# A change to a kernel

A Trainium2 kernel in raw Bass. Each change is traced through the code before it is run; then its result is given, and at the end why.

## The inputs

From the reference program:

~~~python
kernel_name = 'mk_macaron_d2_jaxref_r8_67fc8e'
~~~

The reference program's inputs, by name, type and shape:

~~~text
L0_attn_x: float32 [4, 1024, 128]
L0_attn_W_k: float32 [128, 128]
L0_attn_W_v: float32 [128, 128]
L0_attn_W_o: float32 [128, 128]
L0_ffn_w1: float32 [128, 512]
L0_ffn_b1: float32 [512]
L0_ffn_w2: float32 [512, 128]
L0_ffn_b2: float32 [128]
L1_attn_ln_gamma: float32 [128]
L1_attn_ln_beta: float32 [128]
L1_attn_w_qkv: float32 [3072, 128]
L1_attn_w_out: float32 [128, 1024]
L1_attn_b_out: float32 [128]
L1_ffn_wqkv: float32 [2, 128, 1536]
L1_ffn_q_scale: float32 [2, 64]
L1_ffn_k_scale: float32 [2, 64]
L1_ffn_wo: float32 [2, 512, 128]
L1_ffn_ln_g: float32 [2, 128]
L1_ffn_ln_b: float32 [2, 128]
L1_ffn_w1: float32 [2, 128, 682]
L1_ffn_b1: float32 [2, 682]
L1_ffn_w2: float32 [2, 341, 128]
L1_ffn_b2: float32 [2, 128]
~~~

## The kernel

This version passes the check below. Parts that the changes do not touch are left out, as marked.

~~~python
from contextlib import ExitStack
import concourse.bass as bass
from concourse import mybir
import numpy as np
F32 = mybir.dt.float32
F32R = mybir.dt.float32r
BF16 = mybir.dt.bfloat16
ALU = mybir.AluOpType
ACT = mybir.ActivationFunctionType
AX = mybir.AxisListType
P = 128
B, S = 4, 1024
TPB = S // P
NT = B * TPB
# ... lines 15 to 18 left out
def semaphores(nc, stack, first=100):
    made = []
    def sem(name):
        made.append(stack.enter_context(nc.semaphore(name, num=first + len(made))))
        return made[-1]
    def clear():
        nc.all_engine_barrier(sems_to_clear=range(first, first + len(made)))
    return sem, clear
def row_statistics(nc, c, twice=False):
    with ExitStack() as st:
        sem, clear = semaphores(nc, st, first=200)
# ... lines 30 to 61 left out
def normalise(dve, c, t, dst):
    return dve.tensor_scalar(dst, c.X[:, t, :], c.moments[:, t, 0:1], c.rstd[:, bass.ds(t, 1)], ALU.subtract, ALU.mult)
def gelu_ffn(nc, c, w1_d, b1_d, w2_d, b2_d):
# ... lines 65 to 69 left out
    with ExitStack() as st:
        def sb(name, shape, dt=F32):
            return st.enter_context(nc.sbuf_tensor(c.fresh(name), shape, dt))
# ... lines 73 to 100 left out
        with nc.Block() as block:
            @block.gpsimd
            def _(pool):
# ... lines 104 to 107 left out
                with pool.Fori(0, STEPS) as i:
                    pool.wait_ge(x_ready, i + 1)
                    pool.tensor_tensor(x_b2[:], c.X[:, bass.ds(i * G, G), :], bias, ALU.add).then_inc(x_b2_ready, 1)
            @block.vector
            def _(dve):
# ... lines 113 to 118 left out
                def sums(i):
                    dve.wait_ge(down_ready, i + 1)
                    dve.wait_ge(x_b2_ready, i + 1)
                    dve.scalar_tensor_tensor(c.X[:, bass.ds(i * G, G), :].rearrange("p g e -> p (g e)"), down[:, 0, :], 0.5,
                                             x_b2[:].rearrange("p g e -> p (g e)"),
                                             ALU.mult, ALU.add).then_inc(x_ready, 1)
# ... lines 125 to 128 left out
                with dve.Fori(0, STEPS - 2) as i:
# ... lines 130 to 136 left out
            def _(pe):
# ... lines 138 to 161 left out
                with pe.Fori(0, STEPS - 1) as i:
# ... lines 163 to 165 left out
            def _(act):
# ... lines 167 to 169 left out
                with act.Fori(0, STEPS) as i:
# ... lines 171 to 176 left out
def distance_attention(nc, c, wk_d, wv_d, wo_d, rep_d, sel_d, masks_d):
    HEADS, D = 16, 8
    SCALE = float(np.float32(1) / np.sqrt(np.float32(D)))
    GROUP = 4
    UNITS = B * HEADS // GROUP
    JOBS = TPB * GROUP
    AHEAD = 6
    VALUES = {GROUP * t + 5 + 2 * half + (t + half == 0): (t, half) for t in range(TPB) for half in range(2)}
    SIDES = {8: (0, 0), 12: (0, 1), 20: (1, 0), 24: (1, 1)}
    with ExitStack() as st:
        def sb(name, shape, dt=F32):
            return st.enter_context(nc.sbuf_tensor(c.fresh(name), shape, dt))
# ... lines 189 to 200 left out
        v = [sb(f"v{k}", [P, TPB, GROUP, 32]) for k in range(2)]
        bias = [sb(f"bias{k}", [P, TPB, GROUP]) for k in range(2)]
        e = [sb(f"e{r}", [P, S]) for r in range(2 * GROUP)]
        oT = sb("oT", [P, S])
        inv = sb("inv", [P, TPB, GROUP])
        ctx_all = sb("ctx_all", [P, NT, P])
        flat = "p a n -> p (a n)"
        with ExitStack() as st2:
            sem, clear = semaphores(nc, st2, first=150)
# ... lines 210 to 223 left out
            wo = st2.enter_context(nc.sbuf_tensor(c.fresh("wo"), [P, P], F32))
# ... lines 225 to 227 left out
            with nc.Block() as block:
                @block.sync
                def _(sp):
                    sp.dma_start(wk[:], wk_d).then_inc(loaded, 16)
                    sp.dma_start(wv[:], wv_d).then_inc(loaded, 16)
                    sp.dma_start(wo[:], wo_d).then_inc(loaded, 16)
# ... lines 234 to 236 left out
            with nc.Block() as block:
# ... lines 238 to 245 left out
                def _(pe):
                    pe.wait_ge(loaded, 80)
                    pe.matmul(c.slots[2][:, 0, 0:P], wv[:], wk[:], start=True, stop=True).then_inc(cross_ready, 1)
                    for b in range(B):
                        if b:
                            pe.wait_ge(q_out, b)
                        for t in range(TPB):
                            m = pe.matmul(c.slots[0][:, t // 4, (t % 4) * P:(t % 4 + 1) * P],
                                          xT[:, (b * TPB + t) * P:(b * TPB + t + 1) * P], wk[:], start=True, stop=True)
# ... lines 255 to 257 left out
                        for half in range(2):
                            m = pe.matmul(c.slots[1][:, half, :], wk[:], xT[:, b * S + half * 512:b * S + half * 512 + 512],
                                          start=True, stop=True)
                        m.then_inc(qT_ready, 1)
                        if b == 0:
                            pe.wait_ge(merged_ready, 1)
                            pe.matmul(c.slots[3][:, 0, 0:P], merged[:], wo[:], start=True, stop=True).then_inc(eff_ready, 1)
                @block.scalar
                def _(act):
                    for b in range(B):
                        act.wait_ge(q_ready, b + 1)
                        act.activation(q_all[:, b * TPB:(b + 1) * TPB, :, :].rearrange("p t h d -> p (t h d)"),
# ... lines 270 to 273 left out
                def _(dve):
# ... lines 275 to 280 left out
                    for b in range(B):
                        tiles = slice(b * TPB, (b + 1) * TPB)
                        rows = q_all[:, tiles, :, :].rearrange("p t h d -> p (t h d)")
# ... lines 284 to 288 left out
                        dve.tensor_reduce(bias_all[:, tiles, :].rearrange("p t h -> p (t h)"),
                                          sq[:].rearrange("p (g d) -> p g d", d=D), AX.X, ALU.add).then_inc(norm_ready, 1)
# ... lines 291 to 293 left out
        with ExitStack() as st2:
            sem, clear = semaphores(nc, st2)
            w_loaded = sem("w_loaded")
            p_ready = sem("p_ready")
            step_dve = sem("step_dve")
            p_out = sem("p_out")
# ... lines 300 to 308 left out
            with nc.Block() as block:
                @block.sync
                def _(sp):
                    def load(u, k):
                        sp.dma_start(rep[k][:], rep_d[bass.ds(u % 4, 1)].rearrange("a p c m -> (a p) c m")).then_inc(w_loaded, 16)
                        sp.dma_start(sel[k][:], sel_d[bass.ds(u % 4, 1)].rearrange("a p c m -> (a p) c m")).then_inc(w_loaded, 16)
                    load(0, 0)
                    with sp.Fori(0, UNITS // 2) as i:
                        for k in range(2):
                            sp.wait_ge(p_ready, 4 * i + 2 * k + 2)
                            load(2 * i + k + 1, 1 - k)
                @block.gpsimd
                def _(pool):
                    def rows(u, k):
                        tiles = bass.ds((u // 4 % B) * TPB, TPB)
                        pool.tensor_copy(v[k][:, :, :, 0:D], q_all[:, tiles, bass.ds(u % 4 * GROUP, GROUP), :]).then_inc(v_ready, 1)
                        pool.tensor_copy(bias[k][:], bias_all[:, tiles, bass.ds(u % 4 * GROUP, GROUP)]).then_inc(v_ready, 1)
                    rows(0, 0)
                    with pool.Fori(0, UNITS // 2) as i:
# ... lines 328 to 331 left out
                def _(pe):
                    def sides(u, k, p, half):
                        if p == 0 and half == 0:
                            pe.wait_ge(w_loaded, 32 * u + 32)
                        pe.wait_ge(p_out, 2 * u + p + 1)
                        cols = (u // 4 % B) * S
                        pe.matmul(c.slots[2][:, half, :], rep[k][:, p, :], xT[:, bass.ds(cols + half * 512, 512)],
                                  start=True, stop=False)
                        m = pe.matmul(c.slots[2][:, half, :], sel[k][:, p, :], sqT[:, bass.ds(cols + half * 512, 512)],
                                      start=False, stop=True)
                        if half == 1:
                            m.then_inc(p_ready, 1)
                    def scores(u, k, n):
                        t, j = n % JOBS // GROUP, n % GROUP
                        if n % JOBS in (0, 2):
                            pe.wait_ge(sides_ready, 2 * (u + n // JOBS) + n % JOBS // 2 + 2)
                        pe.wait_ge(e_ready, JOBS * u + n + 1)
                        for half in range(2):
                            m = pe.matmul(c.slots[n % 2][:, half, :], keys[k][j][:, t * P:(t + 1) * P],
                                          query[k][j // 2][:, half * 512:half * 512 + 512], start=True, stop=True)
                        m.then_inc(s_ready, 1)
                    def values(u, k, t, half):
                        pe.wait_ge(e_ready, JOBS * u + 2 + GROUP * t + GROUP)
                        if t == 0 and half == 0:
                            pe.wait_ge(v_ready, 2 * u + 2)
                            pe.wait_ge(ctx_ready, u + 1)
                        for j in range(GROUP):
                            m = pe.matmul(c.slots[3][32 * j:32 * j + 32, half, :], v[k][:, t, j, :],
                                          e[GROUP * (t % 2) + j][:, half * 512:half * 512 + 512],
                                          start=(t == 0), stop=(t == TPB - 1), skip_group_check=True)
                        if t == TPB - 1 and half == 1:
                            m.then_inc(o_ready, 1)
                    def turn(u):
                        pe.wait_ge(o_out, u + 1)
                        for t in range(TPB):
# ... lines 367 to 369 left out
                    for p in range(2):
                        for half in range(2):
                            sides(0, 0, p, half)
                    for n in range(AHEAD):
                        scores(0, 0, n)
                    with pe.Fori(0, UNITS // 2) as i:
                        for k in range(2):
                            u = 2 * i + k
                            for n in range(AHEAD, JOBS + AHEAD):
                                scores(u, k if n < JOBS else 1 - k, n)
# ... lines 380 to 385 left out
                def _(act):
# ... lines 387 to 397 left out
                    with act.Fori(0, UNITS // 2) as i:
# ... lines 399 to 402 left out
                def _(dve):
                    OWN = 5
                    def sides(u, k, p):
# ... lines 406 to 408 left out
                        dve.wait_ge(p_ready, 2 * u + p + 1)
# ... lines 410 to 416 left out
                        for r in (32, 96):
                            dve.scalar_tensor_tensor(quarter[r:r + 32, :], slot[r:r + 32, :], masks[r:r + 32, 6:7],
                                                     quarter[r:r + 32, :].bitcast(F32), ALU.mult, ALU.subtract)\
                               .then_inc(step_dve if r == 32 else p_out, 1)
                        dve.wait_ge(step_dve, own + 3)
                        for j in range(2):
                            m = dve.tensor_scalar(keys[k][2 * p + j][:], key_parts[:].bitcast(F32), masks[:, 2 * j:2 * j + 1],
                                                  masks[:, 2 * j + 1:2 * j + 2], ALU.mult, ALU.add)
                            m.then_inc(step_dve if j == 0 else sides_ready, 1)
                    dve.sem_inc(p_out, 1)
# ... lines 427 to 430 left out
                    with dve.Fori(0, UNITS // 2) as i:
                        for k in range(2):
# ... lines 433 to 441 left out
                            dst = ctx_all[:, bass.ds((u // 4) * TPB, TPB), bass.ds(u % 4 * 32, 32)]
                            dve.tensor_tensor(dst.rearrange("p t (j d) -> p t j d", d=D), rows[:, :, :, 0:D],
                                              inv[:].unsqueeze(3).broadcast_to([P, TPB, GROUP, D]), ALU.mult).then_inc(ctx_ready, 1)
            clear()
        with ExitStack() as st2:
# ... lines 447 to 449 left out
            y_ready = sem("y_ready")
# ... lines 451 to 453 left out
            with nc.Block() as block:
                @block.tensor
                def _(pe):
                    for i in range(NT // G + 1):
# ... lines 458 to 463 left out
                        if i >= 1:
# ... lines 465 to 470 left out
                            m.then_inc(y_ready, 1)
                @block.scalar
                def _(act):
                    for i in range(NT // G):
                        act.wait_ge(turned, i + 1)
                        if i >= 2:
                            act.wait_ge(y_ready, i - 1)
                        act.activation(cT[i % 2], c.slots[i % 2][:, 0, :], ACT.Copy).then_inc(cT_ready, 1)
                @block.vector
                def _(dve):
                    for i in range(NT // G):
                        xs = c.X[:, i * G:(i + 1) * G, :].rearrange("p t d -> p (t d)")
                        dve.wait_ge(y_ready, i + 1)
                        dve.tensor_tensor(xs, c.slots[2 + i % 2][:, 0, :], xs, ALU.add).then_inc(x_ready, 1)
            clear()
def local_layers(nc, c, d):
    HEADS, D, WIN = 8, 64, 64
    PAIRS = HEADS // 2
# ... lines 489 to 502 left out
    with ExitStack() as st:
        def sb(name, shape, dt=F32):
            return st.enter_context(nc.sbuf_tensor(c.fresh(name), shape, dt))
# ... lines 506 to 508 left out
        w_o = sb("w_o", [P, PAIRS, P])
# ... lines 510 to 514 left out
        tables = sb("tables", [P, TPB, 2, 2, D])
# ... lines 516 to 529 left out
        qT = sb("qT", [P, G, PAIRS, P])
        kz = sb("kz", [P, PAIRS, 2, WIN + W])
# ... lines 532 to 538 left out
        attnT = sb("attnT", [P, G, PAIRS, P])
# ... lines 540 to 550 left out
        with ExitStack() as st2:
# ... lines 552 to 556 left out
            with nc.Block() as block:
# ... lines 558 to 563 left out
                def _(dve):
                    dve.memset(kz[:, 2:PAIRS], 0.0).then_inc(zeroed, 1)
# ... lines 566 to 614 left out
        y_ready = sem("y_ready")
# ... lines 616 to 633 left out
        def layer(depth):
            with nc.Block() as block:
                @block.sync
                def _(sp):
                    at = bass.ds(depth, 1)
# ... lines 639 to 646 left out
                def _(pool):
                    def before_projections(u):
                        if u is not FIRST:
                            pool.wait_ge(t1_ready, u)
                        pool.tensor_copy(hs[:], H[:, bass.ds(u % STEPS * G, G), :]).then_inc(hs_ready, 1)
                        if u is not FIRST:
                            pool.wait_ge(v_ready, G * u)
                        pool.tensor_tensor(hT[:, 0:1], hT[:, W:W + 1], flags[:, bass.ds(u % 2, 1)], ALU.mult)\
                            .then_inc(hT_edge, 1)
                    def rotated(u, j):
                        pool.wait_ge(turn_ready, 3 * (G * u + j) + 3)
                        pool.tensor_tensor(rot[:, j, :, :].rearrange(flat), cosine[j % 2][:], sine[j % 2][:], ALU.add)\
# ... lines 659 to 663 left out
                    with pool.Fori(0, STEPS) as i:
# ... lines 665 to 669 left out
                        pool.tensor_tensor(h1_b2[:], h1[:], b2[:].unsqueeze(1).broadcast_to([P, G, P]),
                                           ALU.add).then_inc(h1_b2_ready, 1)
                @block.tensor
                def _(pe):
# ... lines 674 to 683 left out
                    def qk(u, j):
# ... lines 685 to 691 left out
                        for half in range(2):
                            m = pe.matmul(slot(f"qk{j}")[:, half, :], hT[:, j * P:(j + 1) * P],
                                          w_qk[:, half * 512:half * 512 + 512], start=True, stop=True)
# ... lines 695 to 700 left out
                    def attention(i):
                        for j in range(G):
# ... lines 703 to 706 left out
                            elif j == 2:
# ... lines 708 to 711 left out
                            for s in range(2 * PAIRS):
                                m = pe.transpose(slot(job)[:, s // PAIRS, (s % PAIRS) * P:(s % PAIRS + 1) * P],
                                                 rot[:, j, 2 * s:2 * s + 2, :].rearrange("p h d -> p (h d)"), c.ident[:])
                            m.then_inc(tq_ready, 1)
                        for j in range(G):
                            job = f"s{j}"
                            evacuated(i, j)
                            for bank in range(2):
                                mask = band[:, 1, :] if j else band[:, bass.ds(i % 2, 1), :].rearrange("p a n -> p (a n)")
                                pe.matmul(slot(job)[:, bank, :], c.ident_bf[:], mask, start=True, stop=False,
                                          skip_group_check=True)
                                for p in range(2 * bank, 2 * bank + 2):
                                    heads = slot(job)[:, bank, (p % 2) * 256:(p % 2) * 256 + 256].rearrange("q (h k) -> q h k", k=P)
# ... lines 725 to 749 left out
                        for j in range(G):
                            pe.wait_ge(attn_ready, G * i + j + 1)
                            for s in range(PAIRS):
                                m = pe.transpose(slot(f"o{j}")[:, 1, s * P:(s + 1) * P], attn[:, j, s * P:(s + 1) * P], c.ident[:])
                            m.then_inc(ot_ready, 1)
                        for j in range(G):
                            pe.wait_ge(attnT_ready, G * i + j + 1)
                            for s in range(PAIRS):
                                m = pe.matmul(slot(f"o{j}")[:, 0, 0:P], attnT[:, j, s, :], w_o[:, s, :],
                                              start=(s == 0), stop=(s == PAIRS - 1))
                            m.then_inc(y_ready, 1)
# ... lines 761 to 803 left out
                    with pe.Fori(0, STEPS) as i:
# ... lines 805 to 821 left out
                def _(act):
                    act.dma_start(tables[:], c.const["angles"]).then_inc(tables_loaded, 16)
                    act.dma_start(scales[:], d["scales"][bass.ds(depth, 1)].rearrange("a p x y n -> (a p) x y n"))\
# ... lines 825 to 899 left out
                    with act.Fori(0, STEPS) as i:
# ... lines 901 to 917 left out
                def _(dve):
# ... lines 919 to 922 left out
                    def rotate(u, j):
                        qk = slot(f"qk{j}")[:].rearrange("p a (h d) -> p a h d", d=D)
                        place = bass.ds(u % 2 * G + j, 1)
# ... lines 926 to 935 left out
                        dve.tensor_reduce(norm2[:, j, :], sq[j % 2][:].rearrange("p (h d) -> p h d", d=D), AX.X, ALU.add)\
# ... lines 937 to 948 left out
                    def attention(i):
# ... lines 950 to 956 left out
                        for j in range(G):
                            scores = slot(f"s{j}")[:].rearrange("p a (h k) -> p (a h) k", k=P)
                            dve.wait_ge(s_ready, G * i + j + 2)
                            dve.tensor_reduce(top[:, j, :], scores, AX.X, ALU.max).then_inc(top_ready, 1)
# ... lines 961 to 963 left out
                            dve.tensor_tensor(prob[:, j, LONE:HEADS, :], scores[:, LONE:HEADS, :], top[:, j, LONE:HEADS]
                                              .unsqueeze(2).broadcast_to([P, HEADS - LONE, P]), ALU.subtract).then_inc(others_ready, 1)
                        rotate(i + 1, 0)
                        for j in range(G):
                            dve.wait_ge(exp_ready, EXPS * (G * i + j + 1))
                            dve.tensor_reduce(total[:, j, LONE:HEADS], prob[:, j, LONE:HEADS, :], AX.X, ALU.add).then_inc(total_ready, 1)
# ... lines 970 to 978 left out
                        for j in range(G):
                            dve.wait_ge(y_ready, G * i + j + 1)
                            dve.tensor_tensor(h1[:, j, :], slot(f"o{j}")[:, 0, 0:P],
                                              H[:, bass.ds(i * G + j, 1), :].rearrange(flat), ALU.add).then_inc(h1_ready, 1)
                    def t2(i):
                        dve.tensor_tensor(h1T[64:P, 0:1], h1T[64:P, W:W + 1], flags[64:P, bass.ds(i % 2, 1)], ALU.mult)\
# ... lines 985 to 996 left out
                    def hidden(i):
                        for k in range(CH):
                            dve.wait_ge(gate_ready, CH * i + k + 1)
                            dve.scalar_tensor_tensor(hid[k], slot(f"up{k}")[:, 0, :], small[:, 2 + k:3 + k], gate[k],
                                                     ALU.add, ALU.mult).then_inc(hid_ready, 1)
                    def out(i):
                        dve.wait_ge(down_ready, i + 1)
                        dve.wait_ge(h1_b2_ready, i + 1)
                        dve.tensor_tensor(H[:, bass.ds(i * G, G), :].rearrange(flat), slot("down")[:, 0, :],
                                          h1_b2[:].rearrange(flat), ALU.add).then_inc(layer_out, 1)
# ... lines 1007 to 1010 left out
                    dve.tensor_tensor(tables[:].rearrange("p t x y d -> p t (x y d)"), tables[:].rearrange("p t x y d -> p t (x y d)"),
                                      scales[:].rearrange("p x y d -> p (x y d)").unsqueeze(1).broadcast_to([P, TPB, 4 * D]),
# ... lines 1013 to 1020 left out
                    with dve.Fori(0, STEPS) as i:
# ... lines 1022 to 1036 left out
        with nc.Fori(0, 2) as depth:
            layer(depth)
        with ExitStack() as st2:
            sem, clear = semaphores(nc, st2, first=200)
            x_ready = sem("x_ready")
            with nc.Block() as block:
                @block.vector
                def _(dve):
                    for b in range(B):
                        tiles = slice(b * TPB, (b + 1) * TPB)
                        xs = c.X[:, tiles, :].rearrange(flat)
                        dve.scalar_tensor_tensor(xs, H[:, tiles, :].rearrange(flat), 0.5, xs, ALU.mult, ALU.add).then_inc(x_ready, 1)
# ... lines 1049 to 1064 left out
                        dve.wait_ge(turned, i - 1)
                    for j in range(G):
                        normalise(dve, c, i * G + j, xn[:, i % 2, j, :]).then_inc(xn_ready, 1)
            @block.tensor
            def _(pe):
                for i in range(STEPS):
                    pe.wait_ge(xn_ready, G * (i + 1))
                    if i >= 2:
                        pe.wait_ge(columns_ready, i - 1)
                    for j in range(G):
                        m = pe.transpose(c.slots[i % 2][:, 0, j * P:(j + 1) * P], xn[:, i % 2, j, :], c.ident[:])
                    m.then_inc(turned, 1)
            @block.scalar
            def _(act):
                if loaded:
                    act.wait_ge(*loaded)
                for i in range(STEPS):
                    act.wait_ge(turned, i + 1)
                    out = dst[:, i * G * P:(i + 1) * G * P]
                    if gain is None:
                        act.activation(out, c.slots[i % 2][:, 0, :], ACT.Copy).then_inc(columns_ready, 1)
                    else:
                        act.activation(out, c.slots[i % 2][:, 0, :], ACT.Identity, bias=shift,
                                       scale=gain).then_inc(columns_ready, 1)
        clear()
def causal_attention(nc, c, gain_d, shift_d, w_d, wo_d, bias_d):
    HEADS, D = 16, 64
# ... lines 1092 to 1113 stand in the diff
        def sb(name, shape, dt=F32):
            return st.enter_context(nc.sbuf_tensor(c.fresh(name), shape, dt))
        gain = sb("gain", [P, 1])
        shift = sb("shift", [P, 1])
# ... lines 1118 to 1124 stand in the diff
        key = [sb(f"key{k}", [P, S]) for k in range(2)]
        v = [sb(f"v{k}", [P, TPB, P]) for k in range(2)]
        xv = sb("x_batch", [P, S])
        e = [[sb(f"e{r}{h}", [P, S]) for h in range(2)] for r in range(RING)]
        eT = [[sb(f"eT{r}{h}", [P, S]) for h in range(2)] for r in range(RING)]
        nmax = sb("nmax", [P, TICKS, 2])
        total = sb("total", [P, TICKS, 2])
        inv = sb("inv", [P, TICKS, 2])
        oT = sb("oT", [P, S])
        turn = c.slots[2]
        o = c.slots[3]
        with ExitStack() as st2:
            sem, clear = semaphores(nc, st2, first=150)
            loaded = sem("loaded")
            with nc.Block() as block:
                @block.sync
                def _(sp):
                    sp.dma_start(gain[:], gain_d).then_inc(loaded, 16)
                    sp.dma_start(shift[:], shift_d).then_inc(loaded, 16)
                    sp.dma_start(bias[:], bias_d).then_inc(loaded, 16)
                    sp.dma_start(corner_f[:], c.const["corner"].rearrange("p a b n -> p (a b n)")).then_inc(loaded, 16)
            normalised_columns(nc, c, xT, gain[:], shift[:], twice=True, loaded=(loaded, 64))
            clear()
        sem, clear = semaphores(nc, st)
        w_loaded = sem("w_loaded")
        wo_loaded = sem("wo_loaded")
        corner_ready = sem("corner_ready")
        bias_added = sem("bias_added")
        p_ready = sem("p_ready")
        p_out = sem("p_out")
        xv_ready = sem("xv_ready")
        s_ready = sem("s_ready")
        copied = sem("copied")
        e_ready = sem("e_ready")
        inv_ready = sem("inv_ready")
        inv_seen = sem("inv_seen")
        scaled = sem("scaled")
        turned = [sem("turned_bank0"), sem("turned_bank1")]
        eT_out = [sem("eT_bank0_dve"), sem("eT_bank1_act")]
        o_ready = sem("o_ready")
        oT_ready = sem("oT_ready")
        y_ready = sem("y_ready")
        x_ready = sem("x_ready")
        def earlier(u, k, n):
            return (u, k, n) if n >= 0 else (u - 1, 1 - k, n + TICKS)
        def over_units(engine, unit):
            unit(0, 0, first=True)
            unit(1, 1)
            with engine.Fori(0, UNITS // 2 - 2) as i:
                unit(2 * i + 2, 0)
                unit(2 * i + 3, 1)
            unit(UNITS - 2, 0)
            unit(UNITS - 1, 1, last=True)
        with nc.Block() as block:
            @block.sync
# ... lines 1180 to 1202 stand in the diff
                                      start=True, stop=True)
                    else:
                        for t in range(4):
# ... lines 1206 to 1215 stand in the diff
                    for bank in range(edge + 1):
                        lo, hi = bank * 512, min((i + 1) * P, bank * 512 + 512)
                        for h in range(2):
                            rows = slice(64 * h, 64 * h + 64)
                            pe.matmul(c.slots[h][:, bank, 0:hi - lo], q[k][rows, i * P:(i + 1) * P], key[k][rows, lo:hi],
                                      start=True, stop=True)
                    at = i % 4 * P
                    for part in range(2):
                        for h in range(2):
                            rows = slice(64 * h, 64 * h + 64)
                            m = pe.matmul(c.slots[h][:, edge, at:at + P], corner[rows, 0, part, :], corner[rows, 1, part, :],
                                          start=False, stop=(part == 1), skip_group_check=True)
                            if part == 1:
                                m.then_inc(s_ready, 1)
                def transpose(u, n, h, first):
                    pe.wait_ge(scaled, 2 * TICKS * u + 2 * n + h + 1)
                    for bank, at, tiles in pieces(n, h):
                        if not (first and bank_uses(n, h, bank) == 0):
                            pe.wait_ge(eT_out[bank], chunks(u, n, h, bank))
                        for t in range(tiles):
                            m = pe.transpose(turn[:, bank, t * P:(t + 1) * P], e[n % RING][h][:, (at + t) * P:(at + t + 1) * P],
                                             c.ident[:])
# ... lines 1238 to 1287 stand in the diff
                    if n - T_LAG < TICKS:
# ... lines 1289 to 1295 stand in the diff
                    for bank, at, tiles in pieces(n, h):
                        if bank == 0:
                            dve.wait_ge(turned[0], chunks(u, n, h, 0) + 1)
                            dve.tensor_copy(eT[n % RING][h][:, at * P:(at + tiles) * P], turn[:, 0, 0:tiles * P])\
                               .then_inc(eT_out[0], 1)
                def copy_out(u, n, h):
                    cols = (tile_of(n) + 1) * P
                    dve.wait_ge(s_ready, 2 * TICKS * u + 2 * n + h + 1)
                    dve.tensor_scalar(e[n % RING][h][:, 0:cols], c.slots[h][:].rearrange(flat)[:, 0:cols], -1.0, None,
                                      ALU.mult, ALU.min, accum_out=nmax[:, n, h:h + 1]).then_inc(copied, 1)
                def inverse(u, n):
                    dve.wait_ge(e_ready, 2 * TICKS * u + 2 * n + 2)
                    dve.reciprocal(inv[:, n, :], total[:, n, :]).then_inc(inv_ready, 1)
                def gather(u, half):
                    bank = 1 - half
                    dve.wait_ge(o_ready, 2 * u + half + 1)
                    dve.tensor_copy(oT[:, bank * 512:bank * 512 + 512], o[:, bank, :]).then_inc(oT_ready, 1)
                def add(u, half):
                    bank = 1 - half
                    dve.wait_ge(y_ready, 2 * u + half + 1)
                    xs = c.X[:, bass.ds((u // PAIRS) * TPB + 4 * bank, 4), :].rearrange("p t d -> p (t d)")
                    dve.tensor_tensor(xs, o[:, bank, :], xs, ALU.add).then_inc(x_ready, 1)
                def unit(u, k, first=False, last=False):
# ... lines 1319 to 1324 stand in the diff
                            ui, ki, ni = earlier(u, k, n - 1)
                            inverse(ui, ni)
                        copy_out(u, n, 0)
# ... lines 1328 to 1351 stand in the diff
                def project_out(u, m, k):
                    act.wait_ge(p_ready, 6 * u + m + 1)
                    slot = c.slots[m % 2][:, 1, :]
                    cols = slice(m % 2 * HALF, (m % 2 + 1) * HALF)
                    if m < 2:
                        act.activation(q[k][:, cols], slot, ACT.Copy, scale=D ** -0.5).then_inc(p_out, 1)
                    elif m < 4:
                        act.activation(key[k][:, cols], slot, ACT.Copy).then_inc(p_out, 1)
                    else:
                        act.activation(v[k][:, 4 * (m - 4):4 * (m - 3), :].rearrange("p t d -> p (t d)"), slot,
                                       ACT.Copy).then_inc(p_out, 1)
                def evacuate(u, n, h):
                    for bank, at, tiles in pieces(n, h):
                        if bank == 1:
                            act.wait_ge(turned[1], chunks(u, n, h, 1) + 1)
                            act.activation(eT[n % RING][h][:, at * P:(at + tiles) * P], turn[:, 1, 0:tiles * P],
                                           ACT.Copy).then_inc(eT_out[1], 1)
                def exp(u, n, h):
                    part = e[n % RING][h][:, 0:(tile_of(n) + 1) * P]
                    act.wait_ge(copied, 2 * TICKS * u + 2 * n + h + 1)
                    act.activation(part, part, ACT.Exp, bias=nmax[:, n, h:h + 1], scale=-1.0,
                                   accum_out=total[:, n, h:h + 1]).then_inc(e_ready, 1)
                def unit(u, k, first=False, last=False):
                    for n in range(TICKS):
                        turns = n - T_LAG >= 0 or not first
                        ut, kt, nt = earlier(u, k, n - T_LAG)
# ... lines 1378 to 1389 stand in the diff
                    project_out(0, m, 0)
                over_units(act, unit)
                u = UNITS - 1
                for n in range(TICKS - T_LAG, TICKS):
                    evacuate(u, n, 0)
                    evacuate(u, n, 1)
            @block.gpsimd
            def _(pool):
                def scale(u, n, h):
                    part = e[n % RING][h][:, 0:(tile_of(n) + 1) * P]
                    if h == 0:
                        pool.wait_ge(inv_ready, TICKS * u + n + 1)
                        pool.sem_inc(inv_seen, 1)
                    pool.tensor_scalar(part, part, inv[:, n, h:h + 1], 1.0, ALU.mult, ALU.mult).then_inc(scaled, 1)
                def unit(u, k, first=False, last=False):
                    for n in range(TICKS):
                        scale(u, n, 0)
                        scale(u, n, 1)
                        if n == 0 and not last:
                            pool.wait_ge(p_ready, 6 * u + 6)
                            pool.tensor_copy(xv[:], xT[:, bass.ds(((u + 1) // PAIRS) * S, S)]).then_inc(xv_ready, 1)
                wide = bias[:].rearrange("p (t d) -> p t d", t=1).broadcast_to([P, NT, P])
                pool.tensor_tensor(c.X[:], c.X[:], wide, ALU.add).then_inc(bias_added, 1)
                over_units(pool, unit)
        clear()
def host_constants():
# ... lines 1416 to 1426 left out
    D, WIN = 64, 64
    half = np.arange(0, D, 2, dtype=np.float32)
    inv_freq = np.float32(1) / np.float32(10000) ** (half / np.float32(D))
    t = np.arange(S, dtype=np.float32)
    freqs = (t[:, None] * inv_freq[None, :]).astype(np.float64)
    growth = ((half + 0.4 * D) / (1.4 * D)).astype(np.float64)[None, :] ** ((t - S // 2) / (WIN // 2)).astype(np.float64)[:, None]
    both = [np.stack([8 * f * growth, f / growth], axis=1) for f in (np.cos(freqs), np.sin(freqs))]
    angles = np.stack([np.concatenate([both[0], both[0]], axis=2), np.concatenate([-both[1], both[1]], axis=2)], axis=1)
    angles = angles.astype(np.float32).reshape(TPB, P, 2, 2, D).transpose(1, 0, 2, 3, 4)
# ... lines 1436 to 1439 left out
    first = inside & (second | (place >= WIN))
    band = np.stack([np.tile(np.where(m, np.float32(0), np.float32(BIG)), (1, 4)) for m in (first, inside)], axis=1)
# ... lines 1442 to 1480 left out
def open_ctx(nc, st, const):
# ... lines 1482 to 1491 left out
    c.second = st.enter_context(nc.sbuf_tensor("second", [P, NT], F32))
# ... lines 1493 to 1500 left out
def causal_layout(w_qkv, w_out):
    return np.ascontiguousarray(w_qkv.reshape(3, 8, P, P).transpose(1, 3, 0, 2)), np.ascontiguousarray(w_out.T.reshape(8, P, P))
# ... lines 1503 to 1507 left out
def local_layout(wqkv, q_scale, k_scale, wo, ln_g, ln_b, w1, b1, w2, b2):
    n, hid, chunks = wqkv.shape[0], w2.shape[1], 3
    half = np.zeros((n, P, 2, chunks * P), w1.dtype)
    half[:, :, 0, :hid], half[:, :, 1, :hid] = w1[:, :, :hid], w1[:, :, hid:]
    bias = np.zeros((n, 2, chunks * P), b1.dtype)
    bias[:, 0, :hid], bias[:, 1, :hid] = b1[:, :hid], b1[:, hid:]
    down = np.zeros((n, chunks * P, P), w2.dtype)
    down[:, :hid] = w2
    small = np.concatenate([ln_g[:, None], ln_b[:, None], bias.reshape(n, 2 * chunks, P)], axis=1).transpose(0, 2, 1)
    qk = np.stack([q_scale, k_scale], axis=1)
    scales = np.stack([qk, np.concatenate([qk[:, :, 32:], qk[:, :, :32]], axis=2)], axis=1)
    return {
        "w_qk": np.ascontiguousarray(wqkv[:, :, :1024]),
        "w_v": np.ascontiguousarray(wqkv[:, :, 1024:]),
        "w_o": np.ascontiguousarray(wo.reshape(n, 4, P, P).transpose(0, 2, 1, 3)),
        "w1": half.reshape(n, P, 2, chunks, P),
        "w2": np.ascontiguousarray(down.reshape(n, chunks, P, P).transpose(0, 2, 1, 3)),
# ... lines 1525 to 1540 left out
def kernel(**inputs):
# ... lines 1542 to 1547 left out
    names = ["wqkv", "q_scale", "k_scale", "wo", "ln_g", "ln_b", "w1", "b1", "w2", "b2"]
# ... lines 1549 to 1567 left out
~~~

## The check

Each version is built for the chip and then run in the instruction-level simulator with its race detector on. The run must end, and the outputs must be finite and agree with the reference within bounds. A version can fail by a data race, a semaphore race, a deadlock, NaN or inf, wrong values, a read of memory that it has not written, or a refusal by the build. The simulator fills memory that was never written with NaN and refuses most reads of bytes that still belong to an earlier tile.

## Change 1, to the kernel above

~~~diff
--- before.py
+++ after.py
@@ -1092,22 +1092,22 @@
     PAIRS = HEADS // 2
     UNITS = B * PAIRS
     TICKS = TPB
-    WIDE = TICKS // 2
-    USES = 3 * WIDE
+    TILES = (7, 0, 6, 1, 5, 2, 4, 3)
+    USES = 12
     RING = 4
     T_LAG, V_LAG = 2, 3
-    PROJECT = {4: (0, 1), 5: (2, 3), 6: (4, 5)}
+    PROJECT = {1: (0, 1), 3: (2, 3), 5: (4, 5)}
     HALF = S // 2
     flat = "p a n -> p (a n)"
     def tile_of(n):
-        return TPB - 1 - n
+        return TILES[n]
+    def wide(n):
+        return tile_of(n) >= 4
     def pieces(n, h):
         tiles = tile_of(n) + 1
-        return [(0, 0, 4), (1, 4, tiles - 4)] if n < WIDE else [(h, 0, tiles)]
+        return [(0, 0, 4), (1, 4, tiles - 4)] if wide(n) else [(h, 0, tiles)]
     def bank_uses(n, h, bank):
-        if n < WIDE:
-            return 2 * n + h
-        return 2 * WIDE + n - WIDE
+        return sum(1 for m in range(TICKS) for g in range(2) if (m, g) < (n, h) for piece in pieces(m, g) if piece[0] == bank)
     def chunks(u, n, h, bank):
         return USES * u + bank_uses(n, h, bank)
     with ExitStack() as st:
@@ -1118,7 +1118,7 @@
         bias = sb("bias", [P, P])
         xT = sb("xT", [P, NT * P])
         w = sb("w_qkv", [P, 3, P])
-        wo = sb("w_out", [P, P])
+        wo = [sb(f"w_out{k}", [P, P]) for k in range(2)]
         corner_f = sb("corner_f", [P, 4 * P])
         corner = sb("corner", [P, 2, 2, P], BF16)
         q = [sb(f"q{k}", [P, S]) for k in range(2)]
@@ -1180,23 +1180,26 @@
             def _(sp):
                 def load_w(u):
                     sp.dma_start(w[:], w_d[bass.ds(u % PAIRS, 1)].rearrange("a p c e -> (a p) c e")).then_inc(w_loaded, 16)
-                def load_wo(u):
-                    sp.dma_start(wo[:], wo_d[bass.ds(u % PAIRS, 1)].rearrange("a p e -> (a p) e")).then_inc(wo_loaded, 16)
+                def load_wo(u, k):
+                    sp.dma_start(wo[k][:], wo_d[bass.ds(u % PAIRS, 1)].rearrange("a p e -> (a p) e")).then_inc(wo_loaded, 16)
+                def unit(u, k, first=False, last=False):
+                    if not last:
+                        sp.wait_ge(p_ready, 6 * u + 6)
+                        load_w(u + 1)
+                        if not first:
+                            sp.wait_ge(y_ready, 2 * u)
+                        load_wo(u + 1, 1 - k)
                 sp.dma_start(w[:], w_d[0]).then_inc(w_loaded, 16)
-                sp.dma_start(wo[:], wo_d[0]).then_inc(wo_loaded, 16)
-                with sp.Fori(0, UNITS - 1) as u:
-                    sp.wait_ge(p_ready, 6 * u + 6)
-                    load_w(u + 1)
-                    sp.wait_ge(y_ready, 2 * u + 2)
-                    load_wo(u + 1)
+                sp.dma_start(wo[0][:], wo_d[0]).then_inc(wo_loaded, 16)
+                over_units(sp, unit)
             @block.tensor
             def _(pe):
-                def project(u, m):
+                def project(u, m, first=False):
                     if m == 0:
                         pe.wait_ge(w_loaded, 16 * u + 16)
                         pe.wait_ge(xv_ready, u + 1)
-                    if m >= 2:
-                        pe.wait_ge(p_out, 6 * u + m - 1)
+                    if m >= 2 and first:
+                        pe.wait_ge(p_out, m - 1)
                     out = c.slots[m % 2][:, 1, :]
                     if m < 4:
                         j = pe.matmul(out, w[:, m // 2, :], xv[:, m % 2 * HALF:(m % 2 + 1) * HALF],
@@ -1206,10 +1209,12 @@
                             at = (4 * (m - 4) + t) * P
                             j = pe.matmul(out[:, t * P:(t + 1) * P], xv[:, at:at + P], w[:, 2, :], start=True, stop=True)
                     j.then_inc(p_ready, 1)
-                def scores(u, k, n, first):
+                def scores(u, k, n, first, last):
                     i = tile_of(n)
                     if n == 0:
                         pe.wait_ge(p_out, 6 * u + 6)
+                    elif n - 1 in PROJECT and not last:
+                        pe.wait_ge(p_out, 6 * u + 6 + PROJECT[n - 1][-1] + 1)
                     if not (first and n == 0):
                         pe.wait_ge(copied, 2 * TICKS * u + 2 * n)
                     edge = i // 4
@@ -1238,50 +1243,50 @@
                         m.then_inc(turned[bank], 1)
                 def values(u, k, n, first):
                     i = tile_of(n)
-                    if n in (0, WIDE) and not first:
+                    if n in (0, 1) and not first:
                         pe.wait_ge(x_ready, 2 * u - (n == 0))
                     for bank in range(2):
-                        pe.wait_ge(eT_out[bank], chunks(u, n, 1 if n < WIDE else bank, bank) + 1)
+                        pe.wait_ge(eT_out[bank], chunks(u, n, 1 if wide(n) else bank, bank) + 1)
                     for t in range(i + 1):
                         for h in range(2):
                             m = pe.matmul(o[64 * h:64 * h + 64, i // 4, (i % 4) * P:(i % 4 + 1) * P],
                                           v[k][:, t, 64 * h:64 * h + 64], eT[n % RING][h][:, t * P:(t + 1) * P],
                                           start=(t == 0), stop=(t == i), skip_group_check=True)
-                    if i % 4 == 0:
+                    if i in (4, 3):
                         m.then_inc(o_ready, 1)
-                def output(u, half):
+                def output(u, k, half):
                     if half == 0:
                         pe.wait_ge(wo_loaded, 16 * u + 16)
                     pe.wait_ge(oT_ready, 2 * u + half + 1)
                     bank = 1 - half
                     for t in range(4):
                         m = pe.matmul(o[:, bank, t * P:(t + 1) * P], oT[:, (4 * bank + t) * P:(4 * bank + t + 1) * P],
-                                      wo[:], start=True, stop=True)
+                                      wo[k][:], start=True, stop=True)
                     m.then_inc(y_ready, 1)
                 def trailing(u, k, n, first):
                     if n - V_LAG >= 0 or not first:
                         uv, kv, nv = earlier(u, k, n - V_LAG)
                         values(uv, kv, nv, first and n - V_LAG >= 0)
-                        if nv == WIDE:
-                            output(uv, 0)
+                        if nv == TICKS - 1:
+                            output(uv, kv, 0)
                         if nv == 0 and not (first and n - V_LAG >= 0):
-                            output(uv - 1, 1)
+                            output(uv - 1, 1 - kv, 1)
                 def unit(u, k, first=False, last=False):
                     for n in range(TICKS):
                         turns = n - T_LAG >= 0 or not first
                         ut, kt, nt = earlier(u, k, n - T_LAG)
                         if turns:
                             transpose(ut, nt, 0, first and n - T_LAG >= 0)
-                        scores(u, k, n, first)
+                        scores(u, k, n, first, last)
+                        if not last:
+                            for m in PROJECT.get(n, ()):
+                                project(u + 1, m)
                         if turns:
                             transpose(ut, nt, 1, first and n - T_LAG >= 0)
                         trailing(u, k, n, first)
-                        if not last:
-                            for m in PROJECT.get(n, ()):
-                                project(u + 1, m)
                 pe.wait_ge(corner_ready, 1)
                 for m in range(6):
-                    project(0, m)
+                    project(0, m, first=True)
                 over_units(pe, unit)
                 u, k = UNITS - 1, (UNITS - 1) % 2
                 for n in range(TICKS, TICKS + V_LAG):
@@ -1289,7 +1294,8 @@
                         transpose(u, n - T_LAG, 0, False)
                         transpose(u, n - T_LAG, 1, False)
                     values(u, k, n - V_LAG, False)
-                output(u, 1)
+                output(u, k, 0)
+                output(u, k, 1)
             @block.vector
             def _(dve):
                 def evacuate(u, n, h):
@@ -1319,6 +1325,12 @@
                     for n in range(TICKS):
                         turns = n - T_LAG >= 0 or not first
                         ut, kt, nt = earlier(u, k, n - T_LAG)
+                        if n == 3 and not first:
+                            add(u - 1, 0)
+                        if n in (2, 3) and not first:
+                            gather(u - 1, n - 2)
+                        if n == 4 and not first:
+                            add(u - 1, 1)
                         if turns:
                             evacuate(ut, nt, 0)
                         if n > 0 or not first:
@@ -1328,24 +1340,17 @@
                         if turns:
                             evacuate(ut, nt, 1)
                         copy_out(u, n, 1)
-                        if n == 7:
-                            gather(u, 0)
-                        if n == 0 and not first:
-                            add(u - 1, 0)
-                        if n == 3 and not first:
-                            gather(u - 1, 1)
-                        if n == 4 and not first:
-                            add(u - 1, 1)
                 dve.tensor_copy(corner[:].rearrange("p a b n -> p (a b n)"), corner_f[:]).then_inc(corner_ready, 1)
                 dve.wait_ge(bias_added, 1)
                 over_units(dve, unit)
                 u, k = UNITS - 1, (UNITS - 1) % 2
                 inverse(u, TICKS - 1)
-                add(u, 0)
                 for n in range(TICKS - T_LAG, TICKS):
                     evacuate(u, n, 0)
                     evacuate(u, n, 1)
+                gather(u, 0)
                 gather(u, 1)
+                add(u, 0)
                 add(u, 1)
             @block.scalar
             def _(act):
@@ -1378,12 +1383,13 @@
                         if turns:
                             evacuate(ut, nt, 0)
                         exp(u, n, 0)
+                        if not last and n in PROJECT:
+                            project_out(u + 1, PROJECT[n][0], 1 - k)
                         if turns:
                             evacuate(ut, nt, 1)
                         exp(u, n, 1)
-                        if not last:
-                            for m in PROJECT.get(n - 1, ()):
-                                project_out(u + 1, m, 1 - k)
+                        if not last and n in PROJECT:
+                            project_out(u + 1, PROJECT[n][1], 1 - k)
                 act.preload_act_table(ACT.Exp)
                 act.activation(xv[:], xT[:, 0:S], ACT.Copy).then_inc(xv_ready, 1)
                 for m in range(6):
~~~

### Trace

1. Hunks in order.
 - Constants: `TILES` replaces the descending order, `USES = 12`, `PROJECT` moves to ticks 1, 3, 5, and `wide` and `bank_uses` are rewritten. These touch `turned`, `eT_out` and the turn banks.
 - `wo` becomes two SBUF buffers.
 - SP: `load_wo(u, k)` and a per-unit loop waiting on `p_ready` and `y_ready`, incrementing `w_loaded` and `wo_loaded`.
 - PE `project`: the `p_out` wait stays only for `first`.
 - PE `scores`: a new `p_out` wait after projection ticks.
 - PE `values`: `x_ready` waits at n = 0 and 1, `o_ready` at tiles 4 and 3. `output` takes `k`. `trailing`, `unit` and the tail are reordered.
 - DVE: gather and add move to the start of ticks 2, 3, 4, and the tail is reordered.
 - ACT: `project_out` moves between the two exps and after the second.

2. Do the turn-bank counts agree? Wide ticks are 0, 2, 4, 6 (tiles 7, 6, 5, 4), each with two heads and one piece per bank, so 8 per bank. Narrow ticks 1, 3, 5, 7 put h=0 in bank 0 and h=1 in bank 1, adding 4. That gives 12 = `USES`. At (1,1), bank 1 has 2 earlier pieces and `transpose` waits for `eT_out[1]` >= 12u+2, which is ACT's evacuation of (0,1). `values` at n=1 waits for 12u+3 on each bank, and at n=2 for h=1, which is 12u+5. Each count has one incrementing engine. The counts hold.

3. Do projections collide with scores in bank 1 of slots 0 and 1? At tick 1 tile 0 has `edge` 0, so scores use bank 0 only. `pe.wait_ge(copied, 2 * TICKS * u + 2 * n)` gives 16u+2, so both reads of tick 0, bank 1 included, are over. Then m=0 and m=1 write bank 1 while DVE reads columns 0:128 in bank 0. Tick 2 (tile 6) needs bank 1 again: `PROJECT[1][-1] + 1` = 2, so it waits for 6u+8, both ACT reads done. Ticks 3 and 5 give 6u+10 and 6u+12. The removed wait for m >= 2 is therefore covered by the wide scores between the pairs. For unit 0's initial six, `first=True` keeps it.

4. Are `q`, `key`, `v` of the other parity free? Unit u-1's last scores precede `project(u+1, 0)` on PE, whose matmuls complete in program order, and ACT waits on `p_ready`. `v[1-k]` is last read by `values(u-1, 7)` at tick 2, and m=4 is issued at tick 5. First reads in unit u+1 come after `p_out` 6(u+1)+6.

5. Can the earlier projection deadlock over `xv`? `project(u+1, 0)` at tick 1 waits for `xv_ready` u+2. Pool copies after `scale(u,0,0)` and `scale(u,0,1)`, which need `inv_ready` 8u+1, from `inverse(u,0)` in DVE tick 1. Before it, DVE evacuates (u-1,7,0), transposed by PE before scores(u,1). The exps of tick 0 need only tick 0 copies. No cycle. The copy itself waits for `p_ready` 6u+6, so old reads of `xv` are over. SP loads `w` after the same count.

6. The output banks. Bank 1 holds tiles 7, 6, 5, 4, ending at n=6. Bank 0 holds 0, 1, 2, 3, ending at n=7. `if i in (4, 3)` increments `o_ready` to 2u+1 and then 2u+2, after the last tile of each bank. Each column group ends before the next starts in its quadrants, and the two heads use rows 0-63 and 64-127, so a start flag clears no open group.

7. One handover, unit 1 finishing unit 0:
 - PE tick 1 does `values(0, 6)`. DVE tick 2 starts `gather(0,0)` on `o_ready` 1, reading bank 1. PE tick 2 writes bank 0 with `values(0,7)`, then `output(0,0)` waits for `oT_ready` 1 and writes bank 1.
 - DVE tick 3: `add(0,0)` on `y_ready` 1, `gather(0,1)` on `o_ready` 2.
 - PE tick 3: `values(1,0)` waits for `x_ready` 1, then `output(0,1)` waits for `oT_ready` 2.
 - DVE tick 4: `add(0,1)` on `y_ready` 2. PE tick 4: `values(1,1)` waits for `x_ready` 2 before bank 0.
 Every wait looks back. PE tick 3 also needs `scaled` for (1,1), produced from DVE tick 2's inverse, so DVE waiting at tick 4 blocks nothing. The tail does evacuations, gathers, then adds, against values 5, 6, 7, then both outputs, also acyclic.

8. The e and eT rings: tick n reuses slot n-4. PE transposed n-4 at tick n-2, ahead of scores(n), and `values(n-4)` ran at tick n-1, ahead of transpose(n) at tick n+2. Tile width does not alter that order. All reads stay within the width written for that tick.

9. Are the `wo` buffers themselves safe to overwrite? In unit u, `sp.wait_ge(y_ready, 2 * u)` means both outputs of unit u-1 are done, and those read `wo[1-k]`. The overwrite is ordered. The growth is 512 B per partition, small.

10. Does `wo_loaded` still identify its load? SP issues `wo[0]` (increments 0 to 16). In unit 0 it waits for `p_ready` 6, issues `load_w(1)`, skips the `y_ready` wait since `first`, and issues `load_wo(1, 1)`, also 16 on `wo_loaded`. `p_ready` 6 implies only that `w` and `xv` had landed. Nothing waited for `wo[0]`. The first wait, `pe.wait_ge(wo_loaded, 16 * u + 16)` = 16, is in `output(0,0)`, at tick 2 of unit 1. Both DMAs may be in flight once SP has issued the second.

11. Does queue order close it? The Trainium skill's DMA page says completion is not FIFO per issuing engine and that two DMAs in flight sharing one semaphore let a wait pass before the earlier one has fully landed. So SP order alone does not close it. Middle trip, u=5: SP waits for `y_ready` 10, implying `wo_loaded` 80 was met for unit 4, then issues the load for unit 6. The load for unit 5 (to 96) has no wait on `wo_loaded` before that issue, and PE's 96 comes later, in unit 6. The missing `wo_loaded` wait recurs in every unit except the last load, where nothing follows. Formerly `sp.wait_ge(y_ready, 2 * u + 2)` implied PE had consumed load u before load u+1 was issued. That implication went with the block.

12. `w_loaded` by comparison: load u+1 follows `p_ready` 6u+6, which follows PE's wait for 16u+16. It remains serial.

13. Weighing. Tile order, bank counts, projection banks, output handover and waits all close. Data values would most likely be right in simulated time, as the older load has long finished. The likely fault is structural: `wo_loaded` is awaited at a middle total after a second DMA on the same semaphore has been issued. If nothing orders the two DMAs before that wait, a detector that considers possible orders should report a semaphore race there, and the read of `wo[k]` by `output` comes after that wait. Doubt remains over whether the detector treats two DMAs of one queue as ordered. The forecast is a semaphore race on `wo_loaded`.

Verdict before the run: it fails with a semaphore race (chance of passing: 32 in 100).

### Result

The version passed the check.

## Why change 1 passed

A near version deadlocked:

~~~text
DeadlockException: Deadlock detected!
simulate(): machine quiescent with 29 timeline(s) still parked — deadlock:
  core 0 I-4862: parked on SemWait { wait: SyncWait { sync_type: semaphore, id: 100, ant_name: Some("w_loaded"), wait_mode: sem_ge_imm, wait_value: Some(48), wait_reg: None }, receive_overhead_ns: 12 }
  core 0 I-6617: parked on SemWait { wait: SyncWait { sync_type: semaphore, id: 117, ant_name: Some("o_ready"), wait_mode: sem_ge_imm, wait_value: Some(1), wait_reg: None }, receive_overhead_ns: 7 }
[cut]
~~~

From that version to this one (the hunks that bear on the fault; 3 others are left out):

~~~diff
--- before.py
+++ after.py
@@ -1119,5 +1119,5 @@
         xT = sb("xT", [P, NT * P])
         w = sb("w_qkv", [P, 3, P])
-        wo = sb("w_out", [P, P])
+        wo = [sb(f"w_out{k}", [P, P]) for k in range(2)]
         corner_f = sb("corner_f", [P, 4 * P])
         corner = sb("corner", [P, 2, 2, P], BF16)
@@ -1181,13 +1181,16 @@
                 def load_w(u):
                     sp.dma_start(w[:], w_d[bass.ds(u % PAIRS, 1)].rearrange("a p c e -> (a p) c e")).then_inc(w_loaded, 16)
-                def load_wo(u):
-                    sp.dma_start(wo[:], wo_d[bass.ds(u % PAIRS, 1)].rearrange("a p e -> (a p) e")).then_inc(wo_loaded, 16)
+                def load_wo(u, k):
+                    sp.dma_start(wo[k][:], wo_d[bass.ds(u % PAIRS, 1)].rearrange("a p e -> (a p) e")).then_inc(wo_loaded, 16)
+                def unit(u, k, first=False, last=False):
+                    if not last:
+                        sp.wait_ge(p_ready, 6 * u + 6)
+                        load_w(u + 1)
+                        if not first:
+                            sp.wait_ge(y_ready, 2 * u)
+                        load_wo(u + 1, 1 - k)
                 sp.dma_start(w[:], w_d[0]).then_inc(w_loaded, 16)
-                sp.dma_start(wo[:], wo_d[0]).then_inc(wo_loaded, 16)
-                with sp.Fori(0, UNITS - 1) as u:
-                    sp.wait_ge(p_ready, 6 * u + 6)
-                    load_w(u + 1)
-                    sp.wait_ge(y_ready, 2 * u + 2)
-                    load_wo(u + 1)
+                sp.dma_start(wo[0][:], wo_d[0]).then_inc(wo_loaded, 16)
+                over_units(sp, unit)
             @block.tensor
             def _(pe):
@@ -1259,5 +1262,5 @@
                     for t in range(4):
                         m = pe.matmul(o[:, bank, t * P:(t + 1) * P], oT[:, (4 * bank + t) * P:(4 * bank + t + 1) * P],
-                                      wo[:], start=True, stop=True)
+                                      wo[k][:], start=True, stop=True)
                     m.then_inc(y_ready, 1)
                 def trailing(u, k, n, first):
~~~

The riskiest place is SP's queue, which carries both weight loads in order. In unit 1, tick 1, PE runs `project(u + 1, m)`, so `pe.wait_ge(w_loaded, 16 * u + 16)` asks for 48. `output(0, ...)` comes only at ticks 2 and 3.

The near version made SP run `sp.wait_ge(y_ready, 2 * u + 2)` with u = 0 before `load_wo(1)` and `load_w(2)`. `y_ready` 2 needs `output(0,1)`, which stands behind PE's wait for 48: a cycle. The message prints `w_loaded` at 48 and `o_ready` at 1. The second fits `gather(0,0)`, since `values(0,6)` also stands behind the parked projection. SP's own wait is cut from the message, so its part is read from the code.

Here `sp.wait_ge(y_ready, 2 * u)` is skipped in unit 0 and asks for 2 in unit 1. `load_w(2)` stands before that wait and needs only `p_ready` 12, which unit 0 supplies at tick 5. In a middle unit u, `y_ready` 2u comes at PE's tick 3, and `load_w(u + 2)` is needed only at tick 1 of unit u+1.

The later wait is safe for the data because `wo[1 - k]` was last read by unit u-1's outputs, which is what count 2u proves.

The trace in hindsight. Steps 10 and 11 read the DMA page correctly in that an intermediate total alone does not prove the older load landed, but they left out PE's earlier wait `pe.wait_ge(w_loaded, 16 * u + 16)` on a later load of SP's queue. Step 13 built on that omission: in unit 1 PE waits for `w_loaded` 48 at tick 1, before `output(0,0)`, and `load_w(2)` stands behind both `wo` loads on SP's queue, on the same 16 engines, where each increment lands after that engine's earlier writes. Step 13 itself doubted how the detector treats two DMAs of one queue; no printed message shows a report for this pattern. Whether the pattern goes wrong on a chip is not run. The page's hazard stands for a wait that nothing else covers; here PE's `w_loaded` waits come first.

The real risk was not traced. Step 12 closed `w_loaded` with "It remains serial", which answers reuse of the count but not progress. Step 7's "Every wait looks back" covered PE and DVE, not SP. Step 11 quoted the old `sp.wait_ge(y_ready, 2 * u + 2)` only as lost protection. Walking SP through u = 0 and 1 against PE's wait for 48 would have shown that, with projections at tick 1, the old wait deadlocks and the two `wo` buffers exist to relax it.

To carry over. When a consumer is moved earlier in a software pipeline, walk the loading queue's waits in order against the consumer's new place, since a wait guarding one buffer also delays every later load on that queue. Before forecasting a race on a shared DMA semaphore, look for an earlier wait on a later load of the same queue and the same engines, which may already cover both loads.
